# A change to a kernel

A Trainium2 kernel in Tile for eight cores. Each change is traced through the code before it is run; then its result is given, and at the end why.

## The kernel

This version passes the check below.

~~~python
import numpy as np
import ml_dtypes
import concourse.bass as bass
from concourse import mybir
F32 = mybir.dt.float32
BF = mybir.dt.bfloat16
AX = mybir.AxisListType
ALU = mybir.AluOpType
AF = mybir.ActivationFunctionType
PSUM = bass.MemoryType.PSUM
GROUPS = [list(range(8))]
def input_shard_spec():
    c8 = ("core_a", "core_b", "hbm")
    return {
        "x": (("core_a", "core_b"), None, None),
        "L0_xattn_q_proj_w": (c8, None),
        "L0_xattn_k_proj_w": (c8, None),
        "L0_xattn_v_proj_w": (c8, None),
        "L0_xattn_o_proj_w": (None, c8),
        "L0_ffn_base_w": (c8, None),
        "L0_ffn_lora_A": (c8, None, None),
        "L0_ffn_lora_B": (None, c8, None),
    }
C_ID, C_SW, C_CQ, C_SQ, C_CK, C_SK, C_E, C_ML, C_MH, C_SEL = (
    0, 128, 256, 272, 288, 320, 352, 608, 736, 864)
C_W = 880
C_A = 352
def _constants():
    c = np.zeros((2, 128, C_W), np.float32)
    p = np.arange(128)
    k = np.arange(128)
    inv = 1.0 / 10000.0 ** (np.arange(8, dtype=np.float32) / 8)
    for h in range(2):
        c[h, p, C_ID + p] = 1.0
        c[h, p, C_SW + (p + 64) % 128] = 1.0
        c[h, p, C_E + 64 + p % 64] = 408.0
        c[h, p, C_E + 128 + p % 64] = 408.0
        q = (p % 64)[:, None]
        near, far = k[None, :] > q, k[None, :] > q + 64
        lo, hi = (near, far) if h == 0 else (far, near)
        c[h, :, C_ML:C_ML + 128] = np.where(lo, -163.0, 0.0)
        c[h, :, C_MH:C_MH + 128] = np.where(hi, -163.0, 0.0)
        c[h, p, C_SEL + (p % 32) // 2] = -1.0
        tq = np.where(p < 64, h * 64 + p, (3 - h) * 64 + p - 64).astype(np.float32)
        ang = tq[:, None] * inv[None, :]
        c[h, :, C_CQ:C_CQ + 8] = c[h, :, C_CQ + 8:C_CQ + 16] = np.cos(ang) * 0.25
        c[h, :, C_SQ:C_SQ + 8] = -np.sin(ang) * 0.25
        c[h, :, C_SQ + 8:C_SQ + 16] = np.sin(ang) * 0.25
        for t in range(2):
            ang = (p + 128 * t).astype(np.float32)[:, None] * inv[None, :]
            o = C_CK + 16 * t
            c[h, :, o:o + 8] = c[h, :, o + 8:o + 16] = np.cos(ang)
            o = C_SK + 16 * t
            c[h, :, o:o + 8] = -np.sin(ang)
            c[h, :, o + 8:o + 16] = np.sin(ang)
    return c.astype(ml_dtypes.bfloat16)
def kernel(tc, ins, outs):
    nc = tc.nc
    x, out = ins["x"], outs[0]
    cst_d = nc.inline_tensor(_constants(), name="cst")
    hh = nc.sync.partition_id() % 2
    last = [None]
    def mm(*a, **k):
        last[0] = nc.tensor.matmul(*a, skip_group_check=True, **k).ins
    with tc.block(schedule_with_timeline_sim=True), tc.tile_pool(name="sb", bufs=1) as sb, \
            tc.tile_pool(name="wk", bufs=2) as wk, \
            tc.tile_pool(name="fp", bufs=1, space=PSUM) as fp:
        ppp_cm = tc.tile_pool(name="pp", bufs=7, space=PSUM)
        ppp = ppp_cm.__enter__()
        def T(shape, name, dt=BF):
            return sb.tile(shape, dt, name=name)
        nc.scalar.preload_act_table_set("natural_log_exp_and_others")
        fz = T([128, 512], "fz")
        nc.vector.memset(fz[:], 0.0)
        fillps = fp.tile([128, 512], F32, name="fillps")
        cst = T([128, C_A], "cst")
        nc.sync.dma_start(cst[:], cst_d[bass.ds(hh, 1), :, 0:C_A].rearrange("o p w -> p (o w)"))
        xt = T([128, 2, 512], "xt")
        nc.sync.dma_start(xt[:], x[0].rearrange("(t p) e -> p t e", p=128))
        xq = T([128, 512], "xq")
        nc.sync.dma_start(xq[0:64, :], x[0, bass.ds(hh * 64, 64), :])
        nc.sync.dma_start(xq[64:128, :], x[0, bass.ds(192 - hh * 64, 64), :])
        wqkv = T([128, 4, 1536], "wqkv")
        for c in range(3):
            nc.sync.dma_start(wqkv[:, :, c * 512:(c + 1) * 512],
                              ins["L0_attn_qkv_w"][:, c * 512:(c + 1) * 512].rearrange("(k p) c -> p k c", p=128))
        cst2 = T([128, C_W - C_A], "cst2")
        nc.sync.dma_start(cst2[:], cst_d[bass.ds(hh, 1), :, C_A:C_W].rearrange("o p w -> p (o w)"))
        wq = T([128, 4, 512], "wq")
        nc.sync.dma_start(wq[:], ins["L0_xattn_q_proj_w"].rearrange("(j d) i -> d j i", d=128))
        fw = T([88, 512], "fw")
        nc.sync.dma_start(fw[0:64, :], ins["L0_ffn_base_w"][:, :])
        cx = T([128, 2, 512], "cx")
        nc.sync.dma_start(cx[:], ins["ctx_4096"].rearrange("(t b) k e -> (b k) t e", t=2))
        wkk = T([128, 512], "wkk")
        nc.sync.dma_start(wkk[:], ins["L0_xattn_k_proj_w"][:, :])
        wvv = T([128, 512], "wvv")
        nc.sync.dma_start(wvv[:], ins["L0_xattn_v_proj_w"][:, :])
        wo = T([128, 4, 512], "wo")
        nc.sync.dma_start(wo[:], ins["L0_xattn_o_proj_w"].rearrange("(a p) i -> p a i", p=128))
        outw = T([128, 2, 2, 512], "outw")
        ow = ins["L0_attn_out_w"].rearrange("(pp pr e d) o -> e pp pr d o", pp=2, pr=8, e=2)
        for e in range(2):
            for pp in range(2):
                nc.sync.dma_start(outw[:, e, pp, :], ow[e, pp])
        mk = T([128, 64], "mk")
        msk = ins["mask_1x1xSxS2_ff0"]
        nc.sync.dma_start(mk[0:64, :], msk[0, 0, bass.ds(hh * 64, 64), :])
        nc.sync.dma_start(mk[64:128, :], msk[0, 0, bass.ds(192 - hh * 64, 64), :])
        qkvb = T([1, 1536], "qkvb")
        nc.gpsimd.dma_start(qkvb[:], ins["L0_attn_qkv_b"][:].unsqueeze(0))
        outb = T([1, 512], "outb")
        nc.gpsimd.dma_start(outb[:], ins["L0_attn_out_b"][:].unsqueeze(0))
        nrm = T([128, 2], "nrm")
        nc.gpsimd.dma_start(nrm[:, 0:1], ins["L0_xattn_q_norm_w"][:].unsqueeze(1))
        nc.gpsimd.dma_start(nrm[:, 1:2], ins["L0_xattn_k_norm_w"][:].unsqueeze(1))
        nc.gpsimd.dma_start(fw[64:80, :], ins["L0_ffn_lora_A"][0])
        lb = T([64, 8, 16], "lb")
        nc.gpsimd.dma_start(lb[:], ins["L0_ffn_lora_B"].rearrange("e o r -> o e r"))
        nc.gpsimd.dma_start(fw[80:88, :], ins["L0_ffn_gate_w"][:, :])
        bsb = T([128, 512], "bsb")
        nc.sync.dma_start(bsb[:], ins["L0_ffn_base_b"][:].unsqueeze(0).to_broadcast([128, 512]))
        ones = T([1, 128], "ones")
        nc.vector.memset(ones[:], 1.0)
        onec = T([128, 1], "onec")
        nc.vector.memset(onec[:], 1.0)
        epsc = T([128, 1], "epsc", F32)
        nc.vector.memset(epsc[:], 1e-5)
        Qp = T([128, 4, 2, 4, 32], "Qp")
        nc.vector.memset(Qp[:], 0.0)
        NM = T([128, 2, 4, 4, 4, 2], "NM")
        nc.vector.memset(NM[:], 0.0)
        V = T([128, 2, 32, 17], "V")
        nc.vector.memset(V[:], 1.0)
        ident = cst[:, C_ID:C_ID + 128]
        swap = cst[:, C_SW:C_SW + 128]
        cE, cML, cMH, cSEL = C_E - C_A, C_ML - C_A, C_MH - C_A, C_SEL - C_A
        def evac(eng, dst, src):
            (nc.vector.tensor_copy if eng == "v" else nc.scalar.copy)(dst, src)
        def rstd(dst, var, scale):
            ln = wk.tile(list(dst.shape), F32, name="lnv")
            nc.scalar.activation(ln[:], var, AF.Ln, bias=epsc[:], scale=scale)
            nc.scalar.activation(dst, ln[:], AF.Exp, scale=-0.5)
        def trn(src, rows, dst, eng, n=4, pool=None, tag="p"):
            ps = (pool or ppp).tile([128, n, rows], BF, tag=tag, name="trps")
            for k in range(n):
                nc.tensor.transpose(ps[:, k, :], src[:, k * 128:(k + 1) * 128], cst[0:rows, C_ID:C_ID + rows])
            evac(eng, dst, ps[:])
        X = [T([128, 1024 + 384 * h], "X%d" % h) for h in range(2)]
        G = [T([128, 8, 1024 + 384 * h], "G%d" % h) for h in range(2)]
        X2 = [T([128, 8, 576 - 64 * h], "X2%d" % h) for h in range(2)]
        G2 = [T([128, 8, 576 - 64 * h], "G2%d" % h) for h in range(2)]
        def allgather(dst, src, stream, **kw):
            with tc.collective(replica_groups=GROUPS, shared_outs=[dst[:]], sems=1, stream=stream) as cc:
                (rs_,) = cc.sems
                inc = cc.remote_dma_broadcast_einops(dst[:], src, remote_sem=rs_, **kw)
                cc.wait_inc(rs_, inc, acquire=[dst[:]])
        def fill(n, src=None):
            with tc.high_priority(-100000):
              for _ in range(n):
                src = fz[:] if src is None else src
                mm(fillps[:, 0:src.free_size()], fz[:, 0:128], src, start=True, stop=True)
        def wqside(hp):
            for j in range(2):
                trn(wq[:, 2 * hp + j, :], 128,
                    X[hp][:, 0:1024].rearrange("p (k j d) -> p k j d", k=4, j=2)[:, :, j, :], "a")
        cT = T([128, 4, 256], "cT")
        wkT = T([128, 4, 128], "wkT")
        wvT = T([128, 4, 128], "wvT")
        vT = T([128, 256], "vT")
        def kvside():
            for t in range(2):
                trn(cx[:, t, :], 128, cT[:, :, t * 128:(t + 1) * 128], "a")
            trn(wkk[:], 128, wkT[:], "a")
            trn(wvv[:], 128, wvT[:], "a")
        def kvside2():
            kps = ppp.tile([128, 2, 128], F32, tag="p", name="kps")
            for t in range(2):
                for kc in range(4):
                    mm(kps[:, t, :], cT[:, kc, t * 128:(t + 1) * 128], wkT[:, kc, :], start=kc == 0, stop=kc == 3)
            ss = T([128, 2], "ss", F32)
            junk = T([128, 128], "junk")
            for t in range(2):
                nc.scalar.activation(junk[:], kps[:, t, :], AF.Square, accum_out=ss[:, t:t + 1])
            kr_ = T([128, 2], "kr_", F32)
            rstd(kr_[:], ss[:], 1.0 / 128)
            kh = T([128, 2, 128], "kh")
            for t in range(2):
                nc.scalar.activation(kh[:, t, :], kps[:, t, :], AF.Copy, scale=kr_[:, t:t + 1])
            wqk = T([128, 1], "wqk", F32)
            nc.vector.tensor_tensor(wqk[:], nrm[:, 0:1], nrm[:, 1:2], op=ALU.mult)
            nc.vector.tensor_scalar(wqk[:], wqk[:], float(1.0 / np.sqrt(128.0)), None, op0=ALU.mult)
            vps = ppp.tile([128, 256], F32, tag="p", name="vps")
            for kc in range(4):
                mm(vps[:], wvT[:, kc, :], cT[:, kc, :], start=kc == 0, stop=kc == 3)
            nc.scalar.copy(vT[:], vps[:])
            return kh, wqk
        def kvside3(kh, wqk):
            khp = ppp.tile([128, 4, 64], BF, tag="p", name="khp")
            for t in range(2):
                nc.tensor.transpose(khp[:, 2 * t:2 * t + 2, :].rearrange("p a k -> p (a k)"), kh[:, t, :], ident)
            nc.scalar.activation(X2[0][:, 0::2, 512:576], khp[:], AF.Copy, scale=wqk[:])
        woT = T([128, 4, 512], "woT")
        def bside_t(hp):
            for a2 in range(2):
                ps = ppp.tile([128, 2, 2, 128], BF, tag="p", name="wop")
                for a in range(2):
                    for j in range(2):
                        nc.tensor.transpose(ps[:, j, a, :], wo[:, 2 * a2 + a, (2 * hp + j) * 128:(2 * hp + j + 1) * 128], ident)
                evac("a", woT[:, 2 * hp:2 * hp + 2, a2 * 256:(a2 + 1) * 256].rearrange("p j (a o) -> p j a o", a=2), ps[:])
        def bside_b(hp, bs, eng):
            for b in bs:
                ps = ppp.tile([128, 512], F32, tag="p", name="bps")
                for h2 in range(2):
                    mm(ps[64 * h2:64 * h2 + 64, :], vT[:, b * 64:(b + 1) * 64], woT[:, 2 * hp + h2, :], start=True, stop=True)
                evac(eng, X2[hp][:, 2 * b, 0:512], ps[:])
                nc.gpsimd.tensor_copy(X2[hp][:, 2 * b + 1, :], X2[hp][:, 2 * b, :])
        def g2(hp):
            allgather(G2[hp], X2[hp][:], "b%d" % hp, rearrange="R P S F -> S P R F")
        gT = T([128, 4, 8], "gT")
        def ffnside():
            fj = T([88, 512], "fj")
            fm = T([88, 1], "fm", F32)
            nc.scalar.activation(fj[:], fw[:], AF.Copy, accum_out=fm[:])
            nc.gpsimd.tensor_scalar(fm[:], fm[:], -1.0 / 512, None, op0=ALU.mult)
            fc = T([88, 512], "fc")
            nc.gpsimd.tensor_scalar(fc[:], fw[:], fm[:], None, op0=ALU.add)
            fps = ppp.tile([128, 4, 88], BF, tag="p", name="trps")
            for k in range(4):
                nc.tensor.transpose(fps[:, k, :], fc[:, k * 128:(k + 1) * 128], cst[0:88, C_ID:C_ID + 88])
            nc.scalar.copy(X[1][:, 1024:1344].rearrange("p (k o) -> p k o", k=4), fps[:, :, 0:80])
            nc.scalar.copy(gT[:], fps[:, :, 80:88])
            ps = ppp.tile([128, 64], BF, tag="p", name="trps")
            nc.tensor.transpose(ps[:], lb[:].rearrange("o e r -> o (e r)"), cst[0:64, C_ID:C_ID + 64])
            nc.scalar.mul(X[1][:, 1344:1408], ps[:], 2.0)
            allgather(G[1], X[1][:], "g1", repeat="R p f -> S p R f")
        fill(9)
        def scales(var, nm, k):
            lnv = T([128, 1], "lnv" + nm, F32)
            nc.scalar.activation(lnv[:], var, AF.Ln, bias=epsc[:])
            rs = T([128, 1], "rs" + nm, F32)
            nc.scalar.activation(rs[:], lnv[:], AF.Exp, scale=-0.5)
            nl = T([128, 1], "nl" + nm, F32)
            nc.gpsimd.tensor_scalar(nl[:], lnv[:], -0.5, None, op0=ALU.mult)
            rq = T([128, 1], "rq" + nm, F32)
            nc.gpsimd.tensor_scalar(rq[:], rs[:], rs[:], float(k), op0=ALU.mult, op1=ALU.mult)
            return rs, nl, rq, lnv
        def rstd_of(dst, var, rq, nl):
            ln = wk.tile(list(dst.shape), F32, name="lnv")
            nc.scalar.activation(ln[:], var, AF.Ln, bias=epsc[:], scale=rq[:])
            nc.scalar.activation(dst, ln[:], AF.Exp, scale=-0.5, bias=nl[:])
        def diag(v, nm):
            d = T([128, 128], nm)
            nc.gpsimd.tensor_scalar(d[:], ident, v[:], None, op0=ALU.mult)
            return d
        ctxa = T([128, 2, 16, 16], "ctxa")
        xT = T([128, 4, 256], "xT")
        xqT = T([128, 4, 128], "xqT")
        KT = T([128, 2, 4, 128], "KT")
        QT = T([128, 4, 256], "QT")
        QK = T([128, 4, 128], "QK")
        bg = ppp
        if True:
            def one(dt=F32, w=512):
                return bg.tile([128, w], dt, tag="p", name="one")
            for t in range(2):
                trn(xt[:, t, :], 128, xT[:, :, t * 128:(t + 1) * 128], "v", pool=bg, tag="p")
            trn(xq[:], 128, xqT[:], "a", pool=bg, tag="p")
            kp, vp, qp = [one(), one()], [one(), one()], one()
            accs = [(qp[:], lambda kc: xqT[:, kc, :], 0)]
            accs += [(kp[t][:], lambda kc, t=t: xT[:, kc, t * 128:(t + 1) * 128], 512) for t in range(2)]
            accs += [(vp[t][:], lambda kc, t=t: xT[:, kc, t * 128:(t + 1) * 128], 1024) for t in range(2)]
            for ps, _, col in accs:
                mm(ps, ones[:], qkvb[:, col:col + 512], start=True, stop=False)
            for n in (accs[0:1], accs[1:3], accs[3:5]):
                fill(1)
                for ps, lhs, col in n:
                    for kc in range(4):
                        mm(ps, lhs(kc), wqkv[:, kc, col:col + 512], start=False, stop=kc == 3)
            def rope(ps, cc, ss, outs_, eng):
                raw = wk.tile([128, 512], BF, name="raw")
                nc.scalar.copy(raw[:], ps)
                t1 = wk.tile([128, 512], BF, name="t1")
                t2 = wk.tile([128, 512], BF, name="t2")
                v3 = lambda a: a[:].rearrange("p (h d) -> p h d", d=16)
                bc = lambda o, n: cst[:, o:o + n].unsqueeze(1).to_broadcast([128, 32, n])
                eng.tensor_tensor(v3(t1), v3(raw), bc(cc, 16), op=ALU.mult)
                eng.tensor_tensor(v3(t2)[:, :, 0:8], v3(raw)[:, :, 8:16], bc(ss, 8), op=ALU.mult)
                eng.tensor_tensor(v3(t2)[:, :, 8:16], v3(raw)[:, :, 0:8], bc(ss + 8, 8), op=ALU.mult)
                for o, sel in outs_:
                    nc.vector.tensor_tensor(o, sel(t1), sel(t2), op=ALU.add)
            def kside(t, eng):
                kr = wk.tile([128, 512], BF, name="kr")
                rope(kp[t][:], C_CK + 16 * t, C_SK + 16 * t, [(kr[:], lambda a: a[:])], eng)
                return kr
            v5 = lambda a, e: a[:].rearrange("p (kt i e d) -> p kt i e d", kt=4, i=4, e=2)[:, :, :, e, :]
            rope(qp[:], C_CQ, C_SQ, [
                (Qp[:, :, 0, :, 0:16], lambda a: v5(a, 0)),
                (Qp[:, :, 1, :, 16:32], lambda a: v5(a, 1))], nc.vector)
            kr0 = kside(0, nc.vector)
            for t in range(2):
                nc.scalar.copy(V[:, t, :, 0:16], vp[t][:].rearrange("p (h d) -> p h d", d=16))
            kr1 = kside(1, nc.gpsimd)
            fill(2)
            qtp = one(BF, 1024)[:].rearrange("p (k a) -> p k a", k=4)
            for kt in range(4):
                nc.tensor.transpose(qtp[:, kt, 0:128], Qp[:, kt, 0].rearrange("p i d -> p (i d)"), swap)
                nc.tensor.transpose(qtp[:, kt, 128:256], Qp[:, kt, 1].rearrange("p i d -> p (i d)"), ident)
            nc.vector.tensor_copy(QT[:], qtp)
            trn(kr0[:], 128, KT[:, 0], "v", pool=bg, tag="p")
            wqside(0)
            allgather(G[0], X[0][:], "g0", repeat="R p f -> S p R f")
            nc.scalar.copy(QK[:].rearrange("p k (a q) -> p k a q", a=2),
                           qtp.rearrange("p k (a q) -> p k a q", a=4)[:, :, ::3, :])
            def pk(ap):
                return ap.rearrange("p (a b) -> p a b", a=4)[:, ::3, :]
            mx0 = T([128, 4, 2, 4], "mx0")
            mx1 = T([128, 4, 4], "mx1")
            MT = T([128, 2, 256], "MT")
            P0 = T([128, 2, 4, 2, 256], "P0")
            P1 = T([128, 2, 4, 2, 128], "P1")
            RG = range(2)
            R4 = range(4)
            def s0(hf):
                kts = slice(2 * hf, 2 * hf + 2)
                s = [one() for _ in R4]
                for ii in RG:
                    for e in range(2):
                        for j in RG:
                            o = cE + (0 if e == 0 else 128)
                            rb = 64 * j
                            mm(s[2 * j + ii][:, e * 256:(e + 1) * 256].rearrange("p (a k) -> p a k", a=2),
                               cst2[rb:rb + 64, o:o + 128],
                               cst2[rb:rb + 64, cML:cML + 128].unsqueeze(1).to_broadcast([64, 2, 128]),
                               start=e == 0, stop=False)
                for e in range(2):
                    for k2 in range(2):
                        for i in R4:
                            r = 32 * i
                            kt = 2 * hf + k2
                            o = e * 256 + k2 * 128
                            mm(s[i][:, o:o + 128], QT[r:r + 32, kt, e * 128:(e + 1) * 128],
                               KT[r:r + 32, 0, kt, :], start=False, stop=True, tile_position=(r, 0))
                for i in R4:
                    nc.vector.tensor_reduce(mx0[:, i, :, kts],
                                            s[i][:].rearrange("p (e a k) -> p e a k", e=2, a=2), axis=AX.X, op=ALU.max)
            def s1(hf):
                kts = slice(2 * hf, 2 * hf + 2)
                s = [one() for _ in R4]
                for ii in RG:
                    for j in RG:
                        rb = 64 * j
                        mm(s[2 * j + ii][:, 0:256].rearrange("p (a k) -> p a k", a=2),
                           cst2[rb:rb + 64, cE + 64:cE + 192],
                           cst2[rb:rb + 64, cMH:cMH + 128].unsqueeze(1).to_broadcast([64, 2, 128]),
                           start=True, stop=False)
                for k2 in range(2):
                    for i in R4:
                        r = 32 * i
                        kt = 2 * hf + k2
                        mm(s[i][:, k2 * 128:(k2 + 1) * 128], QK[r:r + 32, kt, :],
                           KT[r:r + 32, 1, kt, :], start=False, stop=True, tile_position=(r, 0))
                for i in R4:
                    nc.vector.tensor_reduce(mx1[:, i, kts],
                                            s[i][:, 0:256].rearrange("p (a k) -> p a k", k=128), axis=AX.X, op=ALU.max)
            def nmx(hf):
                kts = slice(2 * hf, 2 * hf + 2)
                for e in range(2):
                    for half in range(2):
                        pr = slice(64 * half, 64 * half + 64)
                        o = NM[pr, e, :, kts, :, e]
                        b0 = mx0[pr, :, e, kts].rearrange("p i k -> p k i").unsqueeze(1).to_broadcast([64, 4, 2, 4])
                        b1 = mx1[pr, :, kts].rearrange("p i k -> p k i").unsqueeze(1).to_broadcast([64, 4, 2, 4])
                        if e == half:
                            nc.vector.tensor_tensor(o, b0, b1, op=ALU.max)
                        else:
                            nc.vector.tensor_copy(o, b0)
            def mtx(hf):
                mtp = one(F32, 256)
                for e in range(2):
                    mm(mtp[:, e * 128:(e + 1) * 128],
                       NM[:, e].rearrange("p c kt i e -> p (c kt i e)"), ident, start=True, stop=True)
                nc.vector.tensor_copy(MT[:, hf, :], mtp[:])
            def selc(r, kt, i):
                pr = kt * 4 + i
                return cst2[r:r + 32, cSEL + pr:cSEL + pr + 1].to_broadcast([32, 128])
            def e0(hf):
                tl = [one() for _ in R4]
                for ii in RG:
                    for j in RG:
                        rb = 64 * j
                        mm(tl[2 * j + ii][:].rearrange("p (a c q) -> p a c q", a=2, c=4)[:, :, 1:3, :],
                           cst2[rb:rb + 64, cML:cML + 128],
                           cst2[rb:rb + 64, cE + 64:cE + 192].rearrange("p (c q) -> p c q", c=2).unsqueeze(1).to_broadcast([64, 2, 2, 64]),
                           start=True, stop=False)
                for k2 in range(2):
                    for i in R4:
                        r = 32 * i
                        mm(tl[i][:, k2 * 256:(k2 + 1) * 256], KT[r:r + 32, 0, 2 * hf + k2, :], QT[r:r + 32, 2 * hf + k2, :],
                           start=False, stop=False, tile_position=(r, 0))
                for k2 in range(2):
                    for i in R4:
                        r = 32 * i
                        mm(tl[i][:, k2 * 256:(k2 + 1) * 256], selc(r, 2 * hf + k2, i), MT[r:r + 32, hf, :],
                           start=False, stop=True, tile_position=(r, 0))
                for i in R4:
                    nc.scalar.activation(P0[:, hf, i].rearrange("p k q -> p (k q)"), tl[i][:], AF.Exp)
            def e1(hf):
                tl = [one() for _ in R4]
                for ii in RG:
                    for j in RG:
                        rb = 64 * j
                        mm(tl[2 * j + ii][:, 0:256].rearrange("p (a q) -> p a q", a=2),
                           cst2[rb:rb + 64, cMH:cMH + 128],
                           cst2[rb:rb + 64, cE + 64:cE + 192].unsqueeze(1).to_broadcast([64, 2, 128]),
                           start=True, stop=False)
                for k2 in range(2):
                    for i in R4:
                        r = 32 * i
                        kt = 2 * hf + k2
                        mm(tl[i][:, k2 * 128:(k2 + 1) * 128], KT[r:r + 32, 1, kt, :], QK[r:r + 32, kt, :],
                           start=False, stop=False, tile_position=(r, 0))
                for k2 in range(2):
                    for i in R4:
                        r = 32 * i
                        mm(tl[i][:, k2 * 128:(k2 + 1) * 128], selc(r, 2 * hf + k2, i), pk(MT[r:r + 32, hf, :]),
                           start=False, stop=True, tile_position=(r, 0))
                for i in R4:
                    nc.scalar.activation(P1[:, hf, i].rearrange("p k q -> p (k q)"), tl[i][:, 0:256], AF.Exp)
            rec = T([128, 2, 16], "rec", F32)
            def pvs(hf, pv):
                for i in range(4):
                    for k2 in range(2):
                        for e in range(2):
                            kt = 2 * hf + k2
                            h = 8 * kt + 2 * i + e
                            sl = ((k2 * 4 + i) * 2 + e) * 17
                            mm(pv[:, sl:sl + 17], P0[:, hf, i, k2, e * 128:(e + 1) * 128],
                               V[:, 0, h, :], start=k2 == 0 and i == 0 and e == 0, stop=False)
                for i in range(4):
                    for k2 in range(2):
                        for e in range(2):
                            kt = 2 * hf + k2
                            h = 8 * kt + 2 * i + e
                            sl = ((k2 * 4 + i) * 2 + e) * 17
                            mm(pv[64 * e:64 * e + 64, sl:sl + 17], P1[:, hf, i, k2, e * 64:(e + 1) * 64],
                               V[:, 1, h, :], start=False, stop=True)
                pvv = pv[:, 0:272].rearrange("p (pr e d) -> p pr e d", pr=8, e=2)
                nc.vector.reciprocal(rec[:, hf, :].rearrange("p (pr e) -> p pr e", e=2), pvv[:, :, :, 16])
                nc.vector.tensor_tensor(
                    ctxa[:, :, hf * 8:(hf + 1) * 8, :].rearrange("p e pr d -> p pr e d"), pvv[:, :, :, 0:16],
                    rec[:, hf, :].rearrange("p (pr e) -> p pr e", e=2).unsqueeze(3).to_broadcast([128, 8, 2, 16]),
                    op=ALU.mult)
            s0(0)
            with tc.high_priority(60):
                trn(kr1[:], 128, KT[:, 1], "v", pool=bg, tag="p")
            wqside(1)
            ffnside()
            s1(0)
            nmx(0)
            kvside()
            mtx(0)
            s0(1)
            fill(4, cT[:, 0, :])
            fill(3, MT[:, 0, :])
            kh, wqk = kvside2()
            e0(0)
            fill(3, vT[:])
            fill(2, P0[:, 0, 0, 0])
            fill(2, P0[:, 0, 1, 0])
            fill(2, P0[:, 0, 2, 0])
            fill(2, P0[:, 0, 3, 0])
            s1(1)
            nmx(1)
            kvside3(kh, wqk)
            bside_t(0)
            mtx(1)
            e1(0)
            fill(2, woT[:, 0, 0:256])
            fill(2, MT[:, 1, :])
            bside_b(0, range(4), "v")
            g2(0)
            fill(1, P1[:, 0, 0].rearrange("p k q -> p (k q)"))
            fill(1, P1[:, 0, 1].rearrange("p k q -> p (k q)"))
            fill(1, P1[:, 0, 2].rearrange("p k q -> p (k q)"))
            fill(1, P1[:, 0, 3].rearrange("p k q -> p (k q)"))
            e0(1)
            pv = one()
            pvs(0, pv[:])
            fill(2, P0[:, 1, 0, 0])
            fill(2, P0[:, 1, 1, 0])
            fill(2, P0[:, 1, 2, 0])
            fill(2, P0[:, 1, 3, 0])
            bside_t(1)
            e1(1)
            ctxT = T([128, 2, 2, 128], "ctxT")
            def ctxt(pp):
                ps = bg.tile([128, 2, 128], BF, tag="p", name="trps")
                for e in range(2):
                    nc.tensor.transpose(ps[:, e, :],
                                        ctxa[:, e, pp * 8:(pp + 1) * 8, :].rearrange("p a d -> p (a d)"),
                                        swap if e == 0 else ident)
                nc.vector.tensor_copy(ctxT[:, :, pp, :], ps[:])
            ao = one()
            mm(ao[:], ones[:], outb[:], start=True, stop=False)
            mm(ao[:], ident, xq[:], start=False, stop=False)
            ctxt(0)
            pv = one()
            pvs(1, pv[:])
            bside_b(1, (0, 1), "a")
            for e in range(2):
                mm(ao[:], ctxT[:, e, 0, :], outw[:, e, 0, :], start=False, stop=False)
            ctxt(1)
            for e in range(2):
                mm(ao[:], ctxT[:, e, 1, :], outw[:, e, 1, :], start=False, stop=e == 1)
            x1 = T([128, 512], "x1")
            st1 = wk.tile([128, 6], F32, name="st")
            nc.vector.bn_stats(st1[:], ao[:])
            mv1 = wk.tile([128, 2], F32, name="mv")
            nc.vector.bn_aggr(mv1[:], st1[:])
            for k in range(2):
                cs = slice(256 * k, 256 * k + 256)
                nc.vector.tensor_scalar(x1[:, cs], ao[:, cs], mv1[:, 0:1], None, op0=ALU.subtract)
            rs1, nl1, rq1, _ = scales(mv1[:, 1:2], "1", 1.0 / 128)
            bside_b(1, (2, 3), "a")
            g2(1)
            x1T = T([128, 4, 128], "x1T")
            for k in range(2):
                trn(x1[:, 256 * k:256 * k + 256], 128, x1T[:, 2 * k:2 * k + 2, :], "a" if k == 0 else "v",
                    n=2, pool=bg, tag="p")
        x2 = T([128, 512], "x2")
        y = T([128, 512], "y")
        ppp_cm.__exit__(None, None, None)
        with tc.tile_pool(name="w3", bufs=4) as w3, tc.tile_pool(name="p2", bufs=2, space=PSUM) as p2, \
                tc.tile_pool(name="pa", bufs=1, space=PSUM) as pa:
            acc = pa.tile([128, 512], F32, name="acc")
            def qpart(u):
                hp, g0 = u // 4, 2 * (u % 4)
                gq = G[hp][:, :, 0:1024].rearrange("p g (k j d) -> p g k j d", k=4, j=2)
                qps = p2.tile([128, 4, 128], F32, tag="q", name="qps")
                for j in range(4):
                    for kc in range(4):
                        mm(qps[:, j, :], gq[:, g0 + j // 2, kc, j % 2, :], x1T[:, kc, :], start=kc == 0, stop=kc == 3)
                qx = w3.tile([128, 4, 128], BF, name="qx")
                qs = w3.tile([128, 4, 128], BF, name="qs")
                nc.scalar.activation(qs[:], qps[:], AF.Square)
                nc.scalar.copy(qx[:], qps[:])
                return qx, qs
            def spart(u, qx, qs):
                g0 = 2 * (u % 4)
                sps = p2.tile([128, 512], F32, tag="sc", name="sps")
                for j in range(4):
                    mm(sps[:, 256 + j:257 + j], qs[:, j, :], onec[:], start=True, stop=True)
                for j in range(4):
                    mm(sps[:, j * 64:(j + 1) * 64], qx[:, j, :], G2[0][:, g0 + j // 2, 512:576], start=True, stop=True)
                rr = w3.tile([128, 4], F32, name="rr")
                rstd_of(rr[:], sps[:, 256:260], rq1, nl1)
                tt = w3.tile([128, 4, 64], F32, name="tt")
                nc.vector.tensor_tensor(tt[:], sps[:, 0:256].rearrange("p (j k) -> p j k", j=4),
                                        rr[:].unsqueeze(2).to_broadcast([128, 4, 64]), op=ALU.mult)
                tm = w3.tile([128, 4, 64], F32, name="tm")
                nc.gpsimd.tensor_tensor(tm[:], tt[:], mk[:].unsqueeze(1).to_broadcast([128, 4, 64]), op=ALU.add)
                nm = w3.tile([128, 4], F32, name="nm")
                nc.vector.tensor_reduce(nm[:], tm[:], axis=AX.X, op=ALU.max)
                z = w3.tile([128, 4, 64], BF, name="z")
                nc.gpsimd.tensor_tensor(z[:], tm[:], nm[:].unsqueeze(2).to_broadcast([128, 4, 64]), op=ALU.subtract)
                pe = w3.tile([128, 4, 64], BF, name="pe")
                nc.scalar.activation(pe[:], z[:], AF.Exp)
                sm_ = w3.tile([128, 4], F32, name="sm_")
                nc.vector.tensor_reduce(sm_[:], pe[:], axis=AX.X, op=ALU.add)
                rc = w3.tile([128, 4], F32, name="rc")
                nc.vector.reciprocal(rc[:], sm_[:])
                pn = w3.tile([128, 4, 64], BF, name="pn")
                eng = nc.gpsimd if u in (1, 3, 5) else nc.vector
                eng.tensor_tensor(pn[:], pe[:], rc[:].unsqueeze(2).to_broadcast([128, 4, 64]), op=ALU.mult)
                return pn
            def apart(u, pn):
                hp, g0 = u // 4, 2 * (u % 4)
                tps = p2.tile([128, 2, 128], BF, tag="tp", name="tps")
                for g in range(2):
                    nc.tensor.transpose(tps[:, g, :], pn[:, 2 * g:2 * g + 2, :].rearrange("p a k -> p (a k)"), ident)
                pt = w3.tile([128, 2, 128], BF, name="pt")
                evac("a" if 2 <= u < 7 else "v", pt[:], tps[:])
                for g in range(2):
                    mm(acc[:], pt[:, g, :], G2[hp][:, g0 + g, 0:512], start=False, stop=u == 7 and g == 1)
                return pt
            qq, pns = {}, {}
            for u in range(12):
                if u < 8:
                    qq[u] = qpart(u)
                if 0 <= u - 1 < 8:
                    pns[u - 1] = spart(u - 1, *qq[u - 1])
                if u == 2:
                    mm(acc[:], diag(rs1, "dg1")[:], x1[:], start=True, stop=False)
                if 0 <= u - 3 < 8:
                    ptu = apart(u - 3, pns[u - 3])
                    fill(1, ptu[:].rearrange("p a q -> p (a q)"))
            fill(2, ptu[:].rearrange("p a q -> p (a q)"))
            x2T = T([128, 4, 128], "x2T")
            for k in range(2):
                cs = slice(256 * k, 256 * k + 256)
                nc.scalar.copy(x2[:, cs], acc[:, cs])
            for k in range(2):
                cs = slice(256 * k, 256 * k + 256)
                trn(x2[:, cs], 128, x2T[:, 2 * k:2 * k + 2, :], "v" if k == 0 else "a", n=2, pool=p2, tag="tp")
            st2 = wk.tile([128, 6], F32, name="st")
            nc.vector.bn_stats(st2[:], x2[:])
            mv2 = wk.tile([128, 2], F32, name="mv")
            nc.vector.bn_aggr(mv2[:], st2[:])
            rs2, nl2, rq2, lnv2 = scales(mv2[:, 1:2], "2", 1.0)
            sd2 = T([128, 1], "sd2", F32)
            nc.scalar.activation(sd2[:], lnv2[:], AF.Exp, scale=0.5)
            dg2 = diag(sd2, "dg2")
            g1 = G[1][:, :, 1024:1344].rearrange("p e (k o) -> p e k o", k=4)
            lo = p2.tile([128, 512], F32, tag="sc", name="lo")
            for kc in range(4):
                mm(lo[:, 0:8], x2T[:, kc, :], gT[:, kc, :], start=kc == 0, stop=kc == 3)
            l2 = p2.tile([128, 128], F32, tag="sc", name="l2")
            for kc in range(4):
                mm(l2[:].rearrange("p (e r) -> p e r", e=8), x2T[:, kc, :], g1[:, :, kc, 64:80],
                   start=kc == 0, stop=kc == 3)
            ff = p2.tile([128, 512], F32, tag="q", name="ff")
            mm(ff[:], ident, x2[:], start=True, stop=False)
            for kc in range(4):
                mm(ff[:].rearrange("p (r o) -> p r o", r=8), x2T[:, kc, :], g1[:, :, kc, 0:64], start=False, stop=False)
            mm(ff[:], dg2[:], bsb[:], start=False, stop=False)
            m8 = T([128, 8], "m8", F32)
            nc.vector.max(m8[:], lo[:, 0:8])
            lg = T([128, 8], "lg", F32)
            nc.vector.tensor_scalar(lg[:], lo[:, 0:8], m8[:, 0:1], None, op0=ALU.subtract)
            ex = T([128, 8], "ex", F32)
            nc.scalar.activation(ex[:], lg[:], AF.Exp, scale=rs2[:])
            sel = T([128, 8], "sel", F32)
            nc.vector.tensor_scalar(sel[:], lo[:, 0:8], m8[:, 1:2], None, op0=ALU.is_ge)
            we = T([128, 8], "we", F32)
            ws = T([128, 1], "ws", F32)
            nc.vector.scalar_tensor_tensor(we[:], ex[:], 1.0, sel[:], op0=ALU.mult, op1=ALU.mult, accum_out=ws[:])
            wr = T([128, 1], "wr", F32)
            nc.vector.reciprocal(wr[:], ws[:])
            lw = T([128, 8, 16], "lw")
            nc.vector.scalar_tensor_tensor(lw[:], l2[:].rearrange("p (e r) -> p e r", e=8), wr[:],
                                           we[:].unsqueeze(2).to_broadcast([128, 8, 16]), op0=ALU.mult, op1=ALU.mult)
            lp = p2.tile([128, 128], BF, tag="tp", name="lp")
            nc.tensor.transpose(lp[:], lw[:].rearrange("p e r -> p (e r)"), ident)
            lT = T([128, 128], "lT")
            nc.vector.tensor_copy(lT[:], lp[:])
            mm(ff[:].rearrange("p (r o) -> p r o", r=8), lT[:], G[1][:, :, 1344:1408], start=False, stop=True)
            st3 = wk.tile([128, 6], F32, name="st")
            nc.vector.bn_stats(st3[:], ff[:])
            mv3 = wk.tile([128, 2], F32, name="mv")
            nc.vector.bn_aggr(mv3[:], st3[:])
            rs3 = T([128, 1], "rs3", F32)
            rstd_of(rs3[:], mv3[:, 1:2], rq2, nl2)
            for k in range(2):
                nc.vector.tensor_scalar(y[:, k * 256:(k + 1) * 256], ff[:, k * 256:(k + 1) * 256], mv3[:, 0:1], rs3[:],
                                        op0=ALU.subtract, op1=ALU.mult)
        for k in range(2):
            ya = T([128, 8, 256], "ya%d" % k)
            allgather(ya, y[:, 256 * k:256 * (k + 1)], "y%d" % k, repeat="R p f -> S p R f")
            yv = ya[:].rearrange("p (b h) f -> p h b f", h=2)
            cs = slice(256 * k, 256 * (k + 1))
            nc.sync.dma_start(out[:, 0:64, cs].rearrange("b p f -> p b f"), yv[0:64, 0])
            nc.scalar.dma_start(out[:, 64:192, cs].rearrange("b p f -> p b f"), yv[:, 1])
            nc.sync.dma_start(out[:, 192:256, cs].rearrange("b p f -> p b f"), yv[64:128, 0])
~~~

## The check

Each version is built for the chip and then run in the instruction-level simulator with its race detector on. The run must end, and the outputs must be finite and agree with the reference within bounds. A version can fail by a data race, a semaphore race, a deadlock, NaN or inf, wrong values, a read of memory that it has not written, or a refusal by the build. The simulator fills memory that was never written with NaN and refuses most reads of bytes that still belong to an earlier tile. Tile gives a tile its slot at its first write; tiles of one tag take their slots in the order in which the code first writes them, while other ready work may be reordered; a deadlock over slots is found when the kernel is built.

## Change 1, to the kernel above

~~~diff
--- before.py
+++ after.py
@@ -9,6 +9,7 @@
 AF = mybir.ActivationFunctionType
 PSUM = bass.MemoryType.PSUM
 GROUPS = [list(range(8))]
+from concourse.libnrt import PhysicalAddress, get_dma_mask_from_physical, logical_to_physical_core_id
 def input_shard_spec():
     c8 = ("core_a", "core_b", "hbm")
     return {
@@ -62,7 +63,10 @@
     last = [None]
     def mm(*a, **k):
         last[0] = nc.tensor.matmul(*a, skip_group_check=True, **k).ins
-    with tc.block(schedule_with_timeline_sim=True), tc.tile_pool(name="sb", bufs=1) as sb, \
+    with tc.tile_pool(name="sb", bufs=1) as sb:
+      ya = sb.tile([128, 8, 512], BF, name="ya")
+      y = sb.tile([128, 512], BF, name="y")
+      with tc.block(schedule_with_timeline_sim=True), \
             tc.tile_pool(name="wk", bufs=2) as wk, \
             tc.tile_pool(name="fp", bufs=1, space=PSUM) as fp:
         ppp_cm = tc.tile_pool(name="pp", bufs=7, space=PSUM)
@@ -132,6 +136,7 @@
         nc.vector.memset(NM[:], 0.0)
         V = T([128, 2, 32, 17], "V")
         nc.vector.memset(V[:], 1.0)
+        nc.gpsimd.memset(ya[:], 0.0)
         ident = cst[:, C_ID:C_ID + 128]
         swap = cst[:, C_SW:C_SW + 128]
         cE, cML, cMH, cSEL = C_E - C_A, C_ML - C_A, C_MH - C_A, C_SEL - C_A
@@ -529,7 +534,6 @@
                 trn(x1[:, 256 * k:256 * k + 256], 128, x1T[:, 2 * k:2 * k + 2, :], "a" if k == 0 else "v",
                     n=2, pool=bg, tag="p")
         x2 = T([128, 512], "x2")
-        y = T([128, 512], "y")
         ppp_cm.__exit__(None, None, None)
         with tc.tile_pool(name="w3", bufs=4) as w3, tc.tile_pool(name="p2", bufs=2, space=PSUM) as p2, \
                 tc.tile_pool(name="pa", bufs=1, space=PSUM) as pa:
@@ -654,11 +658,19 @@
             for k in range(2):
                 nc.vector.tensor_scalar(y[:, k * 256:(k + 1) * 256], ff[:, k * 256:(k + 1) * 256], mv3[:, 0:1], rs3[:],
                                         op0=ALU.subtract, op1=ALU.mult)
-        for k in range(2):
-            ya = T([128, 8, 256], "ya%d" % k)
-            allgather(ya, y[:, 256 * k:256 * (k + 1)], "y%d" % k, repeat="R p f -> S p R f")
-            yv = ya[:].rearrange("p (b h) f -> p h b f", h=2)
-            cs = slice(256 * k, 256 * (k + 1))
-            nc.sync.dma_start(out[:, 0:64, cs].rearrange("b p f -> p b f"), yv[0:64, 0])
-            nc.scalar.dma_start(out[:, 64:192, cs].rearrange("b p f -> p b f"), yv[:, 1])
-            nc.sync.dma_start(out[:, 192:256, cs].rearrange("b p f -> p b f"), yv[64:128, 0])
+      with tc.collective(replica_groups=GROUPS, shared_outs=[ya[:]], sems=1) as cc:
+          for arm in tc.SwitchCoreId([mybir.EngineType.Pool], n=128):
+              r = arm.logical % 8
+              cores = [logical_to_physical_core_id(arm.logical - r + k) for k in range(8)]
+              masks = [get_dma_mask_from_physical(c, cores[0]) for c in cores]
+              pa = PhysicalAddress.from_phys(cores[0])
+              for k in range(2):
+                  cs = slice(256 * k, 256 * (k + 1))
+                  cc.remote_dma(ya[:, r, cs], y[:, cs], remote_sem=cc.sems[0], pid=pa.pnc, routing_id=pa.rid,
+                                dma_engine_mask=masks[r])
+              if r == 0:
+                  cc.wait_inc(cc.sems[0], 2 * sum(bin(m).count("1") for m in masks), acquire=[ya[:]])
+      yv = ya[:].rearrange("p (b h) f -> p h b f", h=2)
+      nc.sync.dma_start(out[:, 0:64, :].rearrange("b p f -> p b f"), yv[0:64, 0])
+      nc.scalar.dma_start(out[:, 64:192, :].rearrange("b p f -> p b f"), yv[:, 1])
+      nc.sync.dma_start(out[:, 192:256, :].rearrange("b p f -> p b f"), yv[64:128, 0])
~~~

### Trace

1. The diff, hunk by hunk.
   - Import: adds `PhysicalAddress`, `get_dma_mask_from_physical` and `logical_to_physical_core_id`.
   - Pools: `sb` moves outside `tc.block`. `ya` [128, 8, 512] BF and `y` [128, 512] BF become tiles of `sb`, made first; `wk`, `fp` and the block nest inside.
   - Setup: adds `nc.gpsimd.memset(ya[:], 0.0)`.
   - Middle: removes the old `y = T([128, 512], "y")`.
   - Tail: removes two `allgather` calls into `ya0`, `ya1` and six output DMAs. Adds one `tc.collective` with one semaphore, a `SwitchCoreId` of 128 arms on Pool, two `cc.remote_dma` per arm, a `wait_inc` in arms with `r == 0`, and three output DMAs.

2. Scope and names. The body of the old `with` is indented by 8 and the new inner `with` stands at 6, so the body still parses as its child. The tail stands at 6: inside `sb`, outside the block. `T` closes over `sb`, which is still open. `ppp_cm.__exit__` is unchanged. The name `pa` is rebound to a `PhysicalAddress` only after the PSUM pool of that name has closed. `yv` is built from `ya`, which is in scope. This closes.

3. Space. Old: two tiles of 8 × 256 × 2 = 4096 bytes, together 8192 per partition, plus `y` at 1024. New: one `ya` of 8 × 512 × 2 = 8192, plus `y` at 1024. Growth is zero in `sb`. PSUM has 7 + 1 banks first, then 1 + 2 × 3 + 1 = 8 banks, as before.

4. The memset. `ya` is in SBUF, so GpSimd may write it. The write covers all 8 × 512 elements on 128 partitions, so no later local read can meet NaN from unwritten bytes. The tile also takes its slot at this write, early in the kernel, with a unique name, so no slot is waited on.

5. Who writes `y`? `nc.vector.tensor_scalar(y[:, k * 256:(k + 1) * 256], ...)` for k = 0 and 1 covers columns 0 to 511. The two sends read `y[:, 0:256]` and `y[:, 256:512]`. Both are local reads of a Tile tile after both writes, so the dependency is recorded. Moving the tile across the block edge does not change its identity.

6. The arms by hand. For logical 0: `r = 0`, `cores` are the physical ids of logical 0 to 7, and both sends go to `ya[:, 0, 0:256]` and `ya[:, 0, 256:512]` on `cores[0]`. For logical 3: `r = 3`, `cores` again start at 0, and the sends land in slot 3 of core 0. For logical 7: slot 7 of core 0. For logical 8: `r = 0`, so the list starts at 8. The last arm, 127: `r = 7`, list 120 to 127, destination 120. In every group of eight the slots 0 to 7 are written once each, on two disjoint halves, all on the group's first core. No two writes overlap.

7. Semaphore count. Each send from rank r uses `masks[r]`, and each rank sends twice. The wait is `2 * sum(bin(m).count("1") for m in masks)`. If rank masks had 16 bits each, the total would be 2 × 8 × 16 = 256. In general it is two increments per set engine bit, summed over the eight ranks, with rank 0's send to itself included. The Trainium skill's DMA page says each participating engine's last descriptor posts a strongly ordered +1 after that engine's data. The wait asks for the complete total, so no subset of increments can satisfy it. Could the two halves sharing one semaphore let an early pass occur? That page warns of sharing when a wait is for part of the stream; here the wait is for all of it. Whether each send posts exactly one increment per set mask bit is inside `remote_dma`, which is not printed.

8. Could a remote write reach core 0 before its memset? Peers finish `y` at unrelated times. The collective declares `shared_outs=[ya[:]]` and all eight cores enter it. The printed `allgather` relies on the same declaration for destinations, and a collective issues ready signals that peers wait for. The memset is an earlier access to that declared tile, so it precedes the ready signal. For ranks 1 to 7 nothing arrives, so their memset has no remote competitor.

9. Could a rank hang? Only the arms with `r == 0` wait. Ranks 1 to 7 receive no increments and wait for none, so no wait is starved. Rank 0's total includes its own sends, issued before the wait in the same arm on Pool. The wait is therefore reachable.

10. Do the output DMAs on core 0 see landed data? `acquire=[ya[:]]` stands inside the arm, and the reads of `yv` come after the collective closes. `yv[0:64, 0]`, `yv[:, 1]` and `yv[64:128, 0]` are reads of `ya`, ordered behind the acquire on SP and ACT by Tile. The condition is per arm, but the switch is one code path per core, so core 0 passes through the wait.

11. Output indices. `yv` is `p h b f` with b = 4, h = 2. Old: `yv[0:64, 0]` to rows 0 to 63, `yv[:, 1]` to rows 64 to 191, `yv[64:128, 0]` to rows 192 to 255, per 256 columns. New: the same with f = 512. The query tokens for h = 0 are 0 to 63 and 192 to 255, and for h = 1 are 64 to 127 and 128 to 191. Slot r = 2b + h carries core r, matching `hh = partition_id % 2`. Core 0's output is complete.

12. What do ranks 1 to 7 write to `out`? Their `ya` holds only the memset zeros, since every `pid=pa.pnc` names `cores[0]`. Even their own slot is sent away and not kept. They then run the three DMAs, so `out` on seven cores is finite and zero. In the earlier version all eight held the complete result. This is wrong wherever the comparison includes those cores. `input_shard_spec` is printed, but no specification of output placement is, so the lines that decide which core's `out` is compared are left out. The zero fill is a read of written bytes, so no NaN and no unwritten read follows from it.

13. Legality of the sends. They are issued on Pool from SBUF to SBUF; no transposing DMA is in the kernel, so the X-bar hazard with remote writes does not arise. Source and destination are both [128, 256] bf16 with contiguous rows of 512 bytes. Partitions come from dim 0. The split over the engines of a narrower mask is not shown.

14. Weighing. No certain race, hang or unwritten read was found. The one material doubt is step 12: seven cores hold zeros, which would give wrong values if replicas are compared. The deliberate collection onto rank 0 fits an output read from the group's first core, where the result is complete. The riskiest new access is core 0's read of `ya`, closed by `cc.wait_inc(..., acquire=[ya[:]])` with the complete count. The forecast is a narrow pass, with wrong values as the main alternative.

Verdict before the run: it passes the check (chance of passing: 54 in 100).

### Result

The version passed the check.

## Why change 1 passed

A near version failed with a data race:

~~~text
concourse.bass_interp.WorkerRaceCondition: Worker process crashed during simulation: 1 (exit code 1)
Worker 1 raised bass_rust.RaceCondition: Multi-core race on ya_99: prior op issued by core 0, current op issued by core 2 (detected on core 0)
WRITE(ya_99) without proper synchronization with prior op READ(ya_99) that updates None to 48, but this WRITE only waited on None >= 32. The prior op is SDMA packets on HWDGE queue of SP (qSPDynamicHW) engines 0,1,2,3,4,5,6,7,8,9,10,11,12,13,14,15 (#21 on engine 0).
[cut]
~~~

From that version to this one:

~~~diff
--- before.py
+++ after.py
@@ -78,5 +78,4 @@
         nc.vector.memset(fz[:], 0.0)
         fillps = fp.tile([128, 512], F32, name="fillps")
-        nc.gpsimd.memset(ya[:], 0.0)
         cst = T([128, C_A], "cst")
         nc.sync.dma_start(cst[:], cst_d[bass.ds(hh, 1), :, 0:C_A].rearrange("o p w -> p (o w)"))
@@ -138,4 +137,5 @@
         V = T([128, 2, 32, 17], "V")
         nc.vector.memset(V[:], 1.0)
+        nc.gpsimd.memset(ya[:], 0.0)
         ident = cst[:, C_ID:C_ID + 128]
         swap = cst[:, C_SW:C_SW + 128]
@@ -662,13 +662,13 @@
           for arm in tc.SwitchCoreId([mybir.EngineType.Pool], n=128):
               r = arm.logical % 8
-              phys = logical_to_physical_core_id(arm.logical - r)
-              mask = get_dma_mask_from_physical(arm.pa.phys, phys)
-              pa = PhysicalAddress.from_phys(phys)
+              cores = [logical_to_physical_core_id(arm.logical - r + k) for k in range(8)]
+              masks = [get_dma_mask_from_physical(c, cores[0]) for c in cores]
+              pa = PhysicalAddress.from_phys(cores[0])
               for k in range(2):
                   cs = slice(256 * k, 256 * (k + 1))
                   cc.remote_dma(ya[:, r, cs], y[:, cs], remote_sem=cc.sems[0], pid=pa.pnc, routing_id=pa.rid,
-                                dma_engine_mask=mask)
+                                dma_engine_mask=masks[r])
               if r == 0:
-                  cc.wait_inc(cc.sems[0], 32, acquire=[ya[:]])
+                  cc.wait_inc(cc.sems[0], 2 * sum(bin(m).count("1") for m in masks), acquire=[ya[:]])
       yv = ya[:].rearrange("p (b h) f -> p h b f", h=2)
       nc.sync.dma_start(out[:, 0:64, :].rearrange("b p f -> p b f"), yv[0:64, 0])
~~~

The riskiest place is core 0's output read of `ya` against the peers' sends into it. By default `cc.wait_inc` only declares a count; the later reads of `acquire=[ya[:]]`, here the three DMAs built on `yv`, wait for it. The number must therefore cover all sixteen sends (eight ranks, two halves). `2 * sum(bin(m).count("1") for m in masks)` does: two sends per rank, one increment per engine in that rank's mask.

The near version announced a literal `32`, which is right only if the eight masks have 16 bits in all. Its reads could start while sends were still landing, and its message reports exactly that pair: a SP-queue `READ(ya_99)` on core 0 and a `WRITE(ya_99)` from core 2 that nothing orders behind or ahead of it. The `48` and `>= 32` there likely belong to the SP read's own completion semaphore, not to the announced total. The mask sizes are not printed, so the true total is not known.

The deciding rule, that an announced count must be the full one where the readers need every send and nothing else orders the sends before them, comes from the code and the tools' settled facts. The Trainium skill's DMA page agrees: an intermediate count does not say which bytes have landed. The move of `memset` likely plays no part, and neither does the rewritten mask line, which by its names still takes the ids of the sender and of the group's first core (neither was run alone).

On a chip. No chip run of this version is shown, and a pass in the simulator leaves that open.

The trace in hindsight. The forecast was right. Step 7 decided it: the total counts both sends of all eight ranks.

Step 9, "Only the arms with `r == 0` wait", is false: by default no arm waits, and the join pads the other arms to the largest count, so dependents after it wait for that on every core. Step 10, "core 0 passes through the wait", is false for the same reason: Pool is not held, the output DMAs wait.

Step 7's one increment per mask bit and step 8's memset-before-ready order rested on unprinted lines. The pass fits both. It also settles step 12's doubt as far as the check goes: zeros on the other seven cores are accepted.

To carry over. When an all-gather is replaced by hand-issued remote sends with a chosen engine mask, check that the announced count sums, over every sender and every send, the engines in that sender's own mask. A number below that sum lets the readers of the destination start before the last send lands.
